# A change to a kernel

A Trainium2 kernel in raw Bass for eight cores. Each change is traced through the code before it is run; then its result is given, and at the end why.

## The inputs

From the reference program:

~~~python
kernel_name = 'mk_vit_tower_cls_d1_tok_img1024_r4_9a590f'
~~~

The reference program's inputs, by name, type and shape, before any split over the cores:

~~~text
x: float32 [16, 512, 256, 4]
cls_tok: float32 [1, 1, 256]
L0_tok_weight: float32 [256, 4]
L0_tok_weighted_sum: float32 [256, 256]
L0_attn_W_kv_down: float32 [256, 128]
L0_attn_W_k_up: float32 [128, 256]
L0_attn_W_v_up: float32 [128, 256]
L0_attn_W_q: float32 [256, 256]
L0_attn_W_q_rope: float32 [256, 32]
L0_attn_W_k_rope: float32 [128, 32]
L0_attn_W_o: float32 [256, 256]
L0_ffn_w_up: float32 [1024, 256]
L0_ffn_w_down: float32 [256, 1024]
~~~

## The kernel

This version passes the check below. Parts that the changes do not touch are left out, as marked.

~~~python
from contextlib import ExitStack
import concourse.bass as bass
from concourse import mybir
F32 = mybir.dt.float32
F32R = mybir.dt.float32r
BF16 = mybir.dt.bfloat16
ALU = mybir.AluOpType
ACT = mybir.ActivationFunctionType
AX_X = mybir.AxisListType.X
P = 128
LN_EPS = 1e-5
RMS_EPS = 1e-8
MASKED = -1e30
def constant_layout(head_count, tokens):
    widths = {"identity": P, "ones": P, "head_of": 2 * head_count, "causal": P, "fold": 64, "select": 2,
              "powers": 8, "rope": tokens}
    at, first = {}, 0
# ... lines 18 to 21 left out
def vit_tower_kernel(nc, x, cls_tok, tok_sum, tok_weight, w_kv_down, w_k_up, w_v_up, w_q,
                     w_q_rope, w_k_rope, w_o, w_ffn_up, w_ffn_down, constants, out):
    B, _, PAIRS, KT, PT = x.shape
    T = PAIRS * PT
# ... lines 26 to 29 left out
    FF = w_ffn_up.shape[1]
    H = 16
# ... lines 32 to 34 left out
    GT = FF // P
# ... lines 36 to 38 left out
    HT = H // FT
# ... lines 40 to 46 left out
    RING = 2
# ... lines 48 to 52 left out
    GU = GT // 2
# ... lines 54 to 58 left out
    PT_AT = {0: (0, 0), 1: (1, 0), 3: (1, 3 * P), 2: (2, 0)}
# ... lines 60 to 63 left out
    P_RING = GH + 1
    ctx = ExitStack()
    with ctx:
# ... lines 67 to 70 left out
        bank = [ctx.enter_context(nc.psum_tensor(f"bank{n}", [P, 512], F32)) for n in range(8)]
        const = sb("const", [P, n_const])
        def table(name):
            first, width = at[name]
            return const[:, first:first + width]
        ident = table("identity")
        ones = table("ones")
# ... lines 78 to 102 left out
        h = sb("h", [P, B, TT, D])
# ... lines 104 to 114 left out
        prod = sb("prod", [P, T])
# ... lines 116 to 121 left out
        probs_room = sb("probs_room", [P, P_RING * PW + below_width])
        probs_T = probs_room[:, 0:P_RING * PW].rearrange("p (s n) -> p s n", n=PW)
        oT = sb("oT", [P, NG, T])
        g_first = P_RING * PW - 2 * RING * T
        g_sq = probs_room[:, g_first:g_first + RING * T].rearrange("p (s n) -> p s n", n=T)
        g_sb = probs_room[:, g_first + RING * T:g_first + 2 * RING * T].rearrange("p (s n) -> p s n", n=T)
        late_x = probs_room[:, KT * D:KT * D + XU * T].rearrange("p (u j n) -> p u j n", u=XU, j=2)
# ... lines 129 to 135 stand in the diff
        moments_next = sb("moments_next", [P, TT, 2])
        col = sb("col", [P, 2, TT])
        base = sb("base", [P, 2, TT])
        root = sb("root", [P, 2, TT])
        base_next = sb("base_next", [P, 1, TT])
        root_next = sb("root_next", [P, 1, TT])
        neg_s0 = sb("neg_s0", [P, 2, TT, H])
# ... lines 143 to 152 left out
        assert FT * FF == GT * D == XU * T
# ... lines 154 to 168 left out
        cls_base, cls_root, base_ffn, root_ffn, col_ffn = (
# ... lines 170 to 199 left out
        filled = [sem(f"bank{n}_filled") for n in range(8)]
        drained = [sem(f"bank{n}_drained") for n in range(8)]
# ... lines 202 to 218 left out
        s_g_sum = sem("g_squares_summed")
        s_g_sq = sem("g_squares_ready")
        s_down = sem("down_used")
        s_out = sem("out_rows_ready")
        s_base = sem("power_base_ready")
# ... lines 224 to 248 left out
        parts = [
            {"front": 0, "schedule": SCHEDULE_0},
            {"attend": 0, "front": 1, "schedule": slots_of(f=F_SLOTS, n=N_SLOTS, u=U_SLOTS[0])},
            {"attend": 1, "back": 0, "schedule": slots_of(u=U_SLOTS[1], b=B_SLOTS[0], B=B_SLOTS[1])},
# ... lines 253 to 255 left out
        for which, chunks in (("f", F_CHUNKS), ("n", F_CHUNKS), ("b", B_CHUNKS), ("B", B_CHUNKS),
# ... lines 257 to 260 left out
        EARLY = PAIRS * XU - 1
        na = [sum("attend" in q for q in parts[:k]) for k in range(len(parts) + 1)]
        nf = [sum("front" in q for q in parts[:k]) for k in range(len(parts) + 1)]
        bank_of, fill_of, read_of, before = {}, {}, {}, {}
        fills, reads = [0] * 8, [0] * 8
        def place(unit, n, own_fill=True):
            bank_of[unit], before[unit] = n, reads[n]
# ... lines 268 to 274 stand in the diff
            turn[banks] += 1
        beside_attention = [False]
        def place_filler(unit):
            place_in_turn(unit, FILLERS if beside_attention[0] else ANY)
        def place_half(unit, p):
            if beside_attention[0]:
                place_in_turn(unit, FILLERS)
            else:
                place(unit, 6 + p)
# ... lines 284 to 295 left out
        def place_back(k, p):
            for i in (2 * p, 2 * p + 1):
                place_filler(("oTok", k, i))
# ... lines 299 to 301 left out
            place_filler(("fT1", k, p))
            count_up("features", "fT1", k, p)
            yield
            place_filler(("y", k, p))
# ... lines 306 to 308 left out
                count_up("rows", "normed", k, i)
            yield
            place_filler(("fT2", k, p))
            count_up("features", "fT2", k, p)
            yield
        def place_ffn(image):
            for m in range(G_CHUNKS):
# ... lines 316 to 327 stand in the diff
            for n in range(PAIRS * XU + 1):
                if n and (n - 1) % XU == 0:
                    place_half(("h", k, (n - 1) // XU), (n - 1) // XU)
                yield
            place_filler(("fT0", k, 0))
            count_up("features", "fT0", k, 0)
            yield
            yield
            place_filler(("fT0", k, 1))
            count_up("features", "fT0", k, 1)
            yield
            for unit in (("c", k), ("q", k, 0), ("rot", k), ("k", k, 0), ("rope", k), ("q", k, 1),
                         ("k", k, 1)):
                place_filler(unit)
                yield
            place_filler(("s0", k))
            for _ in range(S0_PIECES):
                yield
            for p in range(PAIRS):
                place_filler(("v", k, p))
# ... lines 348 to 384 left out
        def steps_of(k):
            first = H * attended.index(k)
# ... lines 387 to 408 left out
        for k, part in enumerate(parts):
# ... lines 410 to 412 left out
            if "attend" in part:
                for g in range(NG):
                    place(("o", k, g), 7, own_fill=False)
# ... lines 416 to 422 left out
        def full(*unit):
            return filled[bank_of[unit]], fill_of[unit]
        def read(*unit):
            return drained[bank_of[unit]], read_of[unit]
        def of(*unit):
            return bank[bank_of[unit]]
        def weight_part(n):
            return slice(n * n_w // W_CHUNKS, (n + 1) * n_w // W_CHUNKS)
        def ternary_part(n):
            return slice(n * TERNARY_WIDTH, (n + 1) * TERNARY_WIDTH)
        def tokens_done(k, u):
            p, n = divmod(u, XU)
            if n == XU - 1:
                return full("h", k, p)
            return s_tok_used, (PAIRS * nf[k] + p) * (XU - 1) + n + 1
        def down_done(u):
            (image, p), n = divmod(u // GU, PAIRS), u % GU
            if n == GU - 1:
# ... lines 441 to 450 stand in the diff
                       "e": ffn(1), "w": weights(), "c": cls(), "u": ternary(), "t": cls_row()}
            for k, part in enumerate(parts):
                def slots(part=part, k=k):
                    for slot in range(3 * len(steps_of(k))):
                        for which in part["schedule"][slot]:
                            next(fillers[which])
                        yield
# ... lines 458 to 465 left out
        def ring_of(k):
            return 2 * RING if k == 0 else RING
        def xT(half, k, u):
            n = u % ring_of(k)
            return xT_halves[half][:, n, :] if n < RING else (q_stack, k_stack)[half][:, GH + n, :]
# ... lines 471 to 480 left out
        with nc.Block() as block:
            @block.sync
            def _(sp):
# ... lines 484 to 497 left out
                def load_stack(image, j):
                    t, first = divmod(2 * j, HT)
                    slot = 2 * (j % GH)
                    for w, stack in ((0, q_stack), (1, k_stack)):
                        rows = scratch[image, w, t].rearrange("r p n -> (r p) n") \
                            .rearrange("(rows j) n -> rows j n", j=HT)
                        sp.dma_start(stack[0:CONTENT, slot:slot + 2, :].bitcast(F32),
                                     rows[:, first:first + 2, :]).then_inc(s_stack[j % GH], 16)
# ... lines 506 to 518 left out
                def project(k, image, t):
                    for w, name in ((0, "q"), (1, "k")):
                        sp.wait_ge(*read(name, k, t))
# ... lines 522 to 544 left out
                def next_pair(k, j):
                    last = j - GH if j >= GH else j + H // 2 - GH
                    sp.wait_ge(*full("sT", k, 2 * last + 1, 2))
# ... lines 548 to 554 left out
                sp.wait_ge(*read("rope", 0))
# ... lines 556 to 578 left out
                sp.wait_ge(*read("rope", 1))
# ... lines 580 to 602 left out
                sp.wait_ge(s_stored, 16 * B + 16 * PAIRS * B)
                for t in range(FT):
                    sp.wait_ge(s_scratch[t], 16 * 4 * B)
            @block.gpsimd
            def _(pool):
                nc.gpsimd.memset(warm[:, :], 0.0).then_inc(s_warm, 1)
                pool.wait_ge(s_tok_in, 32)
                for d in range(DIN // 2, DIN):
                    nc.gpsimd.tensor_tensor(tok_prod[:, FT * d:FT * (d + 1), :], sum_T,
                                            weight_all[:, d:d + 1, :].broadcast_to([P, FT, D]),
                                            ALU.mult).then_inc(s_tok_prod[1], 1)
                def raise_base(base, root, rows, cols, *norm):
                    pool.wait_ge(s_base, raises[norm])
                    nc.gpsimd.tensor_tensor(root[0:rows, :, cols], base[0:rows, :, cols],
                                            powers[0:rows, :, cols], ALU.pow).then_inc(s_root, 1)
                def attend(k, image, slot):
                    for step in steps_of(k):
                        at = step - LAG - 1
                        if head_at(at):
                            for u in range(1, 3):
                                pool.wait_ge(*read("sT", *head_at(at), u))
                            for tiles in DIAGONAL:
                                first, last = (512 * PT_AT[j][0] + PT_AT[j][1] for j in tiles)
                                pair = probs_T[:, at % P_RING, first:2 * last - first].rearrange(
# ... lines 627 to 652 left out
                def cls():
# ... lines 654 to 661 left out
                    pool.wait_ge(*full("cls", 3))
# ... lines 663 to 687 left out
                def front(k, image):
                    for n in range(F_CHUNKS):
                        if n in (PAIRS * XU - 2, PAIRS * XU + 1):
                            p = int(n > PAIRS * XU)
                            cols = slice(2 * p, 2 * p + 2)
# ... lines 693 to 699 left out
                def back(k, image, p):
                    pool.wait_ge(s_p0, na[k])
                    pool.wait_ge(s_ternary, WEIGHTS * TERNARY_STEPS)
                    for i in (2 * p, 2 * p + 1):
                        nc.gpsimd.tensor_tensor(
# ... lines 705 to 707 left out
                            ALU.mult).then_inc(s_p0v0, 1)
                        yield
                    yield
                    raise_base(base, root, P, slice(2 * p, 2 * p + 2), "norm", k, p)
                    yield
                    yield
                    yield
                def ffn(image):
                    for m in range(G_CHUNKS):
# ... lines 717 to 734 stand in the diff
            def _(act):
                def copy(dst, src):
                    return nc.scalar.activation(dst, src, ACT.Copy)
                def load(dst, src, semaphore):
                    act.dma_start(dst, src).then_inc(semaphore, 16)
                def load_rope(j):
# ... lines 741 to 745 left out
                def attend(k, image, slot):
                    for step in steps_of(k):
                        head = head_at(step - LAG)
                        def exponentials(u):
# ... lines 750 to 752 left out
                            act.wait_ge(*full("sT", *head, u))
                            nc.scalar.activation(
                                probs_T[:, at % P_RING, 512 * u:512 * u + n], of("sT", *head, u)[:, 0:n], ACT.Exp,
                                scale=SCALE).then_inc(drained[bank_of[("sT", *head, u)]], 1)
# ... lines 757 to 759 left out
                        if pair_at(step):
                            m = (step - 3) // 2
                            if m >= 2:
                                act.wait_ge(*full("sT", *head_at(2 * m - 3), 2))
                            unit = ("m", *pair_at(step))
                            act.wait_ge(*full(*unit))
                            copy(q_cross[parts[unit[1]]["attend"]][2 * DR:CROSS, m % 2, :],
                                 of(*unit)[2 * DR:CROSS, :]
                                 ).then_inc(drained[bank_of[unit]], 1)
# ... lines 769 to 778 left out
                        if head_at(at) and at % GH == GH - 1:
                            now, hd = head_at(at)
                            act.wait_ge(s_pv, (at + 1) // GH)
                            if hd == GH - 1 and "back" in parts[now]:
                                for i in range(TT):
                                    act.wait_ge(*full("oTok", now, i))
                            copy(oT[:, hd // GH, :], bank[7][:, :]).then_inc(drained[7], 1)
# ... lines 786 to 809 left out
                def features_hi(k, stage, p, halves=(fT_hi, fT_lo)):
                    act.wait_ge(*full(stage, k, p))
                    copy(halves[0][:, :, p * PT:(p + 1) * PT],
                         of(stage, k, p)[:, :].rearrange("p (f n) -> p f n", f=FT)).then_inc(s_fT_hi, 1)
# ... lines 814 to 822 left out
                def ffn(image):
                    for m in range(G_CHUNKS):
                        if m < PAIRS * GU:
                            unit, u = ("g", image, *divmod(m, GU)), PAIRS * GU * image + m
                            act.wait_ge(*full(*unit))
                            if u >= RING:
                                act.wait_ge(s_g_split, u - RING + 1)
                            nc.scalar.activation(g_sb[:, m % RING, :], of(*unit)[:, :], ACT.Gelu
                                                 ).then_inc(drained[bank_of[unit]], 1)
                            act.wait_ge(*read(*unit))
                            if u >= RING:
                                act.wait_ge(*squares_summed(u - RING))
                            nc.scalar.activation(g_sq[:, m % RING, :], g_sb[:, m % RING, :], ACT.Square
                                                 ).then_inc(s_g_sq, 1)
                        yield
                def front(k, image):
                    def take_h(p):
                        act.wait_ge(*full("h", k, p))
                        copy(h[:, image, 2 * p:2 * p + 2, :].rearrange("p i n -> p (i n)"),
                             of("h", k, p)[:, :]).then_inc(drained[bank_of[("h", k, p)]], 1)
# ... lines 843 to 865 left out
                    act.wait_ge(*full("c", k))
                    copy(cT_hi, of("c", k)[:, :]).then_inc(s_half, 1)
# ... lines 868 to 871 left out
                    def half(name, w, t):
                        act.wait_ge(*full(name, k, t))
                        copy(qk[:, w, 0, t, :], of(name, k, t)[:, :]).then_inc(s_half, 1)
# ... lines 875 to 883 left out
                    act.wait_ge(*full("rope", k))
                    copy(rope[:, 0, :], of("rope", k)[0:2 * DR, :]).then_inc(s_half, 1)
# ... lines 886 to 890 left out
                    if k == 0:
                        act.wait_ge(*read("rope", 0))
# ... lines 893 to 898 left out
                    for u in range(PAIRS):
                        act.wait_ge(*full("v", k, u))
# ... lines 901 to 905 left out
                        last.then_inc(drained[bank_of[("v", k, u)]], 1)
# ... lines 907 to 909 left out
            def _(dve):
# ... lines 911 to 918 left out
                for d in range(DIN // 2):
                    nc.vector.tensor_tensor(tok_prod[:, FT * d:FT * (d + 1), :], sum_T,
                                            weight_all[:, d:d + 1, :].broadcast_to([P, FT, D]),
                                            ALU.mult).then_inc(s_tok_prod[0], 1)
# ... lines 923 to 932 left out
                def features_lo(k, stage, p, halves=(fT_hi, fT_lo)):
                    dve.wait_ge(s_fT_hi, counts[("features", stage, k, p)])
                    cols = slice(p * PT, (p + 1) * PT)
                    low(halves[1][:, :, cols], of(stage, k, p)[:, :].rearrange("p (f n) -> p f n", f=FT),
                        halves[0][:, :, cols]).then_inc(drained[bank_of[(stage, k, p)]], 1)
# ... lines 938 to 942 left out
                def norm_row(src, dst, rms, *norm):
# ... lines 944 to 953 left out
                    nc.vector.tensor_scalar(dst, src, mean, scale if rms else rstd,
                                            ALU.subtract, ALU.mult).then_inc(s_cls, 1)
                def take(n, dst, src):
                    dve.wait_ge(*full("cls", n))
                    nc.vector.tensor_copy(dst, src).then_inc(drained[bank_of[("cls", n)]], 1)
# ... lines 959 to 970 left out
                def cls():
# ... lines 972 to 983 left out
                    dve.wait_ge(*full("cls", 2))
# ... lines 985 to 994 left out
                    nc.vector.tensor_copy(k0_rope[:, :], tiny[:, 13:14].broadcast_to([P, H])
                                          ).then_inc(drained[bank_of[("cls", 2)]], 1)
                    yield
                    dve.wait_ge(*full("cls", 3))
                    nc.vector.tensor_copy(v0_all[:, :], of("cls", 3)[:, 0:D])
                    nc.vector.tensor_tensor(row[0:1, 0, :], of("cls", 3)[0:1, 256:256 + D], row[0:1, 0, :],
                                            ALU.add).then_inc(drained[bank_of[("cls", 3)]], 1)
                    yield
                def ternary():
                    width = FT * FF // ABS_STEPS
                    for w in range(WEIGHTS):
# ... lines 1006 to 1014 left out
                        dve.wait_ge(*full("total", w))
                        nc.vector.reduce_sum(tiny[:, w:w + 1], of("total", w)[:, 0:ABS_STEPS], AX_X
                                             ).then_inc(drained[bank_of[("total", w)]], 1)
                        dve.wait_ge(*read("total", w))
                        link(nc.vector.tensor_scalar(tiny[:, 2 + w:3 + w], tiny[:, w:w + 1],
                                                     1.0 / (D * FF), 0.5, ALU.mult, ALU.mult))
                        nc.vector.tensor_scalar(tiny[:, 4 + w:5 + w], tiny[:, 2 + w:3 + w], -1.0, None,
                                                ALU.mult).then_inc(s_bounds, 1)
# ... lines 1023 to 1031 left out
                def cls_row():
                    dve.wait_ge(*read("cls", 3))
# ... lines 1034 to 1036 left out
                    dve.wait_ge(*read("cls", 4))
# ... lines 1038 to 1040 left out
                    dve.wait_ge(*full("cls", 5))
                    nc.vector.reduce_sum(tiny[:, 48:56], of("cls", 5)[:, 0:2 * GT].rearrange(
                        "p (g c) -> p g c", c=2), AX_X).then_inc(drained[bank_of[("cls", 5)]], 1)
                    dve.wait_ge(*read("cls", 5))
                    nc.vector.engine_nop().then_inc(s_cls, 1)
# ... lines 1046 to 1052 left out
                    dve.wait_ge(*full("cls", 6))
# ... lines 1054 to 1060 left out
                    nc.vector.reciprocal(tiny[0:1, 2:3], tiny[0:1, 1:2]
                                         ).then_inc(drained[bank_of[("cls", 6)]], 1)
                    yield
                    dve.wait_ge(*read("cls", 6))
                    dve.wait_ge(*full("cls", 7))
                    nc.vector.scalar_tensor_tensor(
                        out=row[0:1, 1, :], in0=of("cls", 7)[0:1, 0:D], scalar=tiny[0:1, 2:3],
                        in1=row[0:1, 0, :], op0=ALU.mult, op1=ALU.add
                        ).then_inc(drained[bank_of[("cls", 7)]], 1)
                    dve.wait_ge(*read("cls", 7))
                    nc.vector.engine_nop().then_inc(s_cls_row, 1)
# ... lines 1072 to 1076 left out
                def attend(k, image, slot):
                    if nf[k]:
                        dve.wait_ge(*read("s0", k - 1))
                    for step in steps_of(k):
                        hd = step % H
                        for u, tiles in enumerate(((2, 0), (3,))):
                            if head_at(step):
                                if u == 0 and hd % 2 == 0 and step >= 2:
                                    dve.wait_ge(s_shift, step // 2)
                                dve.wait_ge(*full("s", k, hd, u))
# ... lines 1087 to 1091 left out
                                last.then_inc(drained[bank_of[("s", k, hd, u)]], 1)
                            slot()
                        if head_at(step) and hd % 2:
                            both = slice(hd - 1, hd + 1)
                            dve.wait_ge(*full("s", k, hd, 2))
                            nc.vector.reduce_max(
                                row_max[:, :, 1:2], of("s", k, hd, 2)[:, :].rearrange("p (j n) -> p j n", j=2),
                                AX_X).then_inc(drained[bank_of[("s", k, hd, 2)]], 1)
                            for unit in ((hd - 1, 1), (hd, 0), (hd, 1), (hd, 2)):
                                dve.wait_ge(*read("s", k, *unit))
# ... lines 1102 to 1108 left out
                def back(k, image, p):
                    tiles = slice(2 * p, 2 * p + 2)
# ... lines 1111 to 1113 left out
                    for i in (2 * p, 2 * p + 1):
                        dve.wait_ge(*full("oTok", k, i))
# ... lines 1116 to 1120 left out
                        nc.vector.tensor_tensor(w, o[:, :, 0:HD], w, ALU.add
                                                ).then_inc(drained[bank_of[("oTok", k, i)]], 1)
                        dve.wait_ge(*read("oTok", k, i))
                        nc.vector.tensor_tensor(
                            rows[:, i, :].rearrange("p (n d) -> p n d", d=HD), w,
                            recip[:, i, :].unsqueeze(2).broadcast_to([P, H, HD]),
                            ALU.mult).then_inc(s_xn_b, 1)
# ... lines 1128 to 1130 left out
                    dve.wait_ge(*full("y", k, p))
                    sums = here[:, tiles, :].rearrange("p i n -> p (i n)")
                    nc.vector.tensor_tensor(sums, of("y", k, p)[:, :], sums, ALU.add
                                            ).then_inc(drained[bank_of[("y", k, p)]], 1)
                    dve.wait_ge(*read("y", k, p))
                    moments_of((2 * p, 2 * p + 1), here, stats, moments)
                    var = moments[:, tiles, 1]
                    nc.vector.tensor_scalar(base[:, 0, tiles], var, 1.0, LN_EPS, ALU.mult, ALU.add)
                    nc.vector.tensor_scalar(base[:, 1, tiles], var, 1.0, 0.0, ALU.mult, ALU.add
                                            ).then_inc(s_base, 1)
                    yield
                    rms, scale, rstd = col[:, 0, tiles], col[:, 1, tiles], root[:, 0, tiles]
                    dve.wait_ge(s_root, raises[("norm", k, p)])
                    link(nc.vector.tensor_tensor(rms, rstd, root[:, 1, tiles], ALU.mult))
                    link(nc.vector.tensor_scalar(rms, rms, RMS_EPS, None, ALU.add))
                    link(nc.vector.reciprocal(rms, rms))
                    link(nc.vector.tensor_tensor(scale, rstd, rms, ALU.mult))
                    for i in (2 * p, 2 * p + 1):
                        norm(rows, here, moments, col[:, 1, :], i).then_inc(s_xn_b, 1)
                    yield
                    features_lo(k, "fT2", p, ffn_in[image])
                    yield
                def ffn(image):
                    for t in range(FT):
                        dve.wait_ge(s_scratch[t], 16 * 4 * B)
                    for m in range(G_CHUNKS):
                        if m in (GU + 2, PAIRS * GU + 2):
                            final(image, int(m > GU + 2))
                        if m < PAIRS * GU:
                            u = PAIRS * GU * image + m
                            dve.wait_ge(*read("g", image, *divmod(m, GU)))
                            if u >= G_RING:
                                dve.wait_ge(*down_done(u - G_RING))
                            g = g_sb[:, m % RING, :]
                            link(nc.vector.tensor_copy(g_hi[:, m % G_RING, :], g))
                            low(g_lo[:, m % G_RING, :], g, g_hi[:, m % G_RING, :]).then_inc(s_g_split, 1)
                        if m in (GU + 1, PAIRS * GU + 1):
# ... lines 1168 to 1174 stand in the diff
                            dve.wait_ge(*read("ss", image, p))
                            nc.vector.engine_nop().then_inc(s_base, 1)
                        yield
                def final(image, p):
                    tiles = slice(2 * p, 2 * p + 2)
                    rms, scale = col_ffn[:, 0, tiles], col_ffn[:, 1, tiles]
                    dve.wait_ge(s_root, raises[("ss", image, p)])
                    link(nc.vector.tensor_scalar(rms, root_ffn[:, 1, tiles], RMS_EPS, None, ALU.add))
                    link(nc.vector.reciprocal(scale, rms))
                    dve.wait_ge(*full("d", image, p))
                    for i in range(2):
                        last = nc.vector.scalar_tensor_tensor(
                            out=(xn, xn_next)[image][:, 2 * p + i, :],
                            in0=of("d", image, p)[:, i * D:i * D + D],
                            scalar=scale[:, i:i + 1], in1=h[:, image, 2 * p + i, :],
                            op0=ALU.mult, op1=ALU.add)
                    last.then_inc(drained[bank_of[("d", image, p)]], 1)
                    dve.wait_ge(*read("d", image, p))
                    nc.vector.engine_nop().then_inc(s_out, 1)
                def front(k, image):
                    done = PAIRS * XU * nf[k]
                    def moments_next_of(p):
                        tiles = slice(2 * p, 2 * p + 2)
                        dve.wait_ge(*read("h", k, p))
                        moments_of((2 * p, 2 * p + 1), h[:, image], stats_next, moments_next)
                        nc.vector.tensor_scalar(base_next[:, 0, tiles], moments_next[:, tiles, 1], 1.0,
                                                LN_EPS, ALU.mult, ALU.add).then_inc(s_base_next, 1)
# ... lines 1202 to 1228 left out
                    def half(unit, dst, src, hi):
                        halves[0] += 1
                        dve.wait_ge(s_half, halves[0])
                        low(dst, src, hi).then_inc(drained[bank_of[unit]], 1)
# ... lines 1233 to 1240 left out
                    dve.wait_ge(*full("rot", k))
                    nc.vector.tensor_tensor(prod[:, :], of("rot", k)[:, :], table("rope"),
                                            ALU.mult).then_inc(drained[bank_of[("rot", k)]], 1)
# ... lines 1244 to 1254 left out
                    dve.wait_ge(*full("s0", k))
# ... lines 1256 to 1258 left out
                    nc.vector.tensor_tensor(neg_s0[:, image, :, :], neg_s0[:, image, :, :], s0[:, :, 1, :],
                                            ALU.subtract).then_inc(drained[bank_of[("s0", k)]], 1)
# ... lines 1261 to 1265 left out
            def _(pe):
                fT = (fT_hi, fT_lo)
                cT = (cT_hi, cT_lo)
                def claim(*unit):
                    if before[unit] > 0:
                        pe.wait_ge(drained[bank_of[unit]], before[unit])
                    return bank[bank_of[unit]]
                def product(dst, pairs, lows=0, lows_ready=()):
                    for n, (lhsT, rhs) in enumerate(pairs):
                        if n == len(pairs) - lows:
                            for ready in lows_ready:
                                pe.wait_ge(*ready)
                        last = nc.tensor.matmul(dst, lhsT, rhs, start=n == 0, stop=n == len(pairs) - 1)
                    return last
                def fill(unit, dst, pairs, *lows):
                    product(dst, pairs, *lows).then_inc(filled[bank_of[unit]], 1)
# ... lines 1282 to 1286 left out
                def transpose_features(k, stage, p, rows, ready, count):
                    dst = claim(stage, k, p)
                    for j in range(2):
                        i = 2 * p + j
                        pe.wait_ge(ready, count(i))
                        for f in range(FT):
                            at_col = f * PT + j * P
                            last = nc.tensor.transpose(dst[:, at_col:at_col + P],
                                                       rows[:, i, f * P:f * P + P], ident)
                    last.then_inc(filled[bank_of[(stage, k, p)]], 1)
                def scores(k, hd, u):
# ... lines 1298 to 1306 left out
                    for n, (i, at_slot, c) in enumerate(products):
                        nc.tensor.matmul(dst[:, c:c + P * (i + 1)], q_stack[0:ROWS, at_slot, i * P:i * P + P],
                                         k_stack[0:ROWS, at_slot, 0:P * (i + 1)], start=n == 0, stop=False,
                                         skip_group_check=True)
# ... lines 1311 to 1317 left out
                    last.then_inc(filled[bank_of[("s", k, hd, u)]], 1)
                def shift_rows(k, m):
# ... lines 1320 to 1325 left out
                    last.then_inc(filled[bank_of[("m", k, m)]], 1)
                def transposed_scores(k, hd, u):
# ... lines 1328 to 1332 left out
                    if u == 0 and hd % 2 == 0:
                        pe.wait_ge(*read("m", k, hd // 2))
                    dst = claim("sT", k, hd, u)
                    tiles = [j for j in (0, 3, 1, 2) if PT_AT[j][0] == u]
                    for j in tiles:
                        c, n = PT_AT[j][1], T - j * P
                        keys = slice(j * P, j * P + P)
                        nc.tensor.matmul(dst[:, c:c + n], k_stack[0:ROWS, slot, keys],
                                         q_stack[0:ROWS, slot, j * P:T],
                                         start=j == tiles[0], stop=False,
                                         skip_group_check=True)
# ... lines 1344 to 1346 left out
                    last.then_inc(filled[bank_of[("sT", k, hd, u)]], 1)
# ... lines 1348 to 1360 left out
                def attend(k, image, slot):
                    for step in steps_of(k):
# ... lines 1363 to 1374 left out
                        if last_head and last_head[1] % GH == GH - 1:
                            part, hd = last_head
                            if hd == GH - 1:
                                for u in range(2):
                                    pe.wait_ge(*read("v", part - 1, u))
# ... lines 1380 to 1389 left out
                def row_to_columns(n, ready):
# ... lines 1391 to 1394 left out
                    last.then_inc(filled[bank_of[("cls", n)]], 1)
# ... lines 1396 to 1398 left out
                def cls():
# ... lines 1400 to 1404 left out
                    pe.wait_ge(*read("cls", 0))
# ... lines 1406 to 1411 left out
                    pe.wait_ge(*read("cls", 1))
# ... lines 1413 to 1421 left out
                    pe.wait_ge(*read("cls", 2))
# ... lines 1423 to 1436 left out
                def cls_row():
# ... lines 1438 to 1446 left out
                    last.then_inc(filled[bank_of[("cls", 5)]], 1)
# ... lines 1448 to 1455 left out
                    last.then_inc(filled[bank_of[("cls", 6)]], 1)
                    yield
                    pe.wait_ge(*read("cls", 6))
# ... lines 1459 to 1461 left out
                    last.then_inc(filled[bank_of[("cls", 7)]], 1)
                    yield
                def back(k, image, p):
                    rows = (xn, xn_next)[image]
                    pe.wait_ge(*read("o", k - 1, NG - 1))
                    for i in (2 * p, 2 * p + 1):
# ... lines 1468 to 1471 left out
                        last.then_inc(filled[bank_of[("oTok", k, i)]], 1)
# ... lines 1473 to 1484 left out
                    last.then_inc(filled[bank_of[("y", k, p)]], 1)
# ... lines 1486 to 1490 left out
                def ffn(image):
                    halves = ffn_in[image]
                    def up(p, n):
                        if n == 0:
                            pe.wait_ge(s_fT_hi, counts[("features", "fT2", 2 + image, p)])
                        dst = claim("g", image, p, n)
                        for j in range(2):
                            ft = 2 * n + j
                            last = product(dst[:, j * PT:j * PT + PT],
                                           [(up_T[:, f, ft * P:ft * P + P],
                                             halves[c][:, f, p * PT:p * PT + PT])
                                            for c in range(2) for f in range(FT)],
                                           FT, [read("fT2", 2 + image, p)] if n + j == 0 else ())
                        last.then_inc(filled[bank_of[("g", image, p, n)]], 1)
                    def down(m):
                        p, n = divmod(m, GU)
                        pe.wait_ge(s_g_split, PAIRS * GU * image + m + 1)
                        dst = claim("d", image, p) if n == 0 else of("d", image, p)
                        for j in range(2):
                            for i in range(2):
                                at_col = j * PT + i * P
                                for c, data in enumerate((g_hi, g_lo)):
                                    last = nc.tensor.matmul(
                                        dst[:, i * D:i * D + D], data[:, m % G_RING, at_col:at_col + P],
# ... lines 1515 to 1542 stand in the diff
                        p, n = divmod(u, XU)
                        unit = PAIRS * XU * nf[k] + u
                        own_weights = k == 0 and p == 0
                        dst = claim("h", k, p) if n == 0 else of("h", k, p)
                        for c, (data, w) in enumerate(((0, tok_hi), (0, tok_lo), (1, tok_hi))):
                            if c < 2 and own_weights:
                                pe.wait_ge((s_tok_hi, s_tok_lo)[c], n + 1)
                            if c != 1:
                                pe.wait_ge((s_xT_hi, s_xT_lo)[data], unit + 1)
                            for j in range(2):
                                for i in range(2):
                                    at_col = j * PT + i * P
                                    last = nc.tensor.matmul(
                                        dst[:, i * D:i * D + D], xT(data, k, u)[:, at_col:at_col + P],
                                        w[:, 2 * n + j, :], start=n + j + i + c == 0,
                                        stop=n == XU - 1 and j == 1 and c == 2, skip_group_check=True)
                        last.then_inc(filled[bank_of[("h", k, p)]] if n == XU - 1 else s_tok_used, 1)
# ... lines 1560 to 1589 left out
                    pe.wait_ge(*read("rot", k))
# ... lines 1591 to 1596 left out
                    for t in range(FT):
                        pe.wait_ge(*read("q", k, t))
                    if k == 0:
                        pe.wait_ge(*read("cls", 2))
                    dst = claim("s0", k)
                    for i in range(TT):
# ... lines 1603 to 1613 left out
                        if i == TT - 1:
                            last.then_inc(filled[bank_of[("s0", k)]], 1)
                        yield
                    for u in range(PAIRS):
# ... lines 1618 to 1623 left out
                        last.then_inc(filled[bank_of[("v", k, u)]], 1)
# ... lines 1625 to 1631 left out
def shape_constants(head_count, tokens, head_dim, rope_dim):
# ... lines 1633 to 1635 left out
    def put(name, value):
        first, n = at[name]
# ... lines 1638 to 1696 left out
~~~

## The check

Each version is built for the chip and then run in the instruction-level simulator with its race detector on. The run must end, and the outputs must be finite and agree with the reference within bounds. A version can fail by a data race, a semaphore race, a deadlock, NaN or inf, wrong values, a read of memory that it has not written, or a refusal by the build. The simulator fills memory that was never written with NaN and refuses most reads of bytes that still belong to an earlier tile.

## Change 1, to the kernel above

~~~diff
--- before.py
+++ after.py
@@ -129,7 +129,6 @@
         g_halves = qk[:, :, :, :, :].rearrange("p w a t n -> p (w a t) n")
         g_hi = g_halves[:, 0:G_RING, :]
         g_lo = g_halves[:, G_RING:2 * G_RING, :]
-        g_acc = prod
         stats = sb("stats", [P, TT, 6])
         moments = sb("moments", [P, TT, 2])
         stats_next = sb("stats_next", [P, TT, 6])
@@ -268,7 +267,8 @@
             fills[n] += own_fill
             reads[n] += 1
             fill_of[unit], read_of[unit] = fills[n], reads[n]
-        SCORES, PROBS, FILLERS, ANY = (0, 1, 6), (2, 3), (4, 5), (0, 1, 2, 3, 4, 5)
+        SCORES, PROBS, FILLERS, ANY = (0, 1, 6), (2, 3), (4, 5), (0, 1, 2, 3, 4)
+        SQUARES = 5
         turn = dict.fromkeys((SCORES, PROBS, FILLERS, ANY), 0)
         def place_in_turn(unit, banks):
             place(unit, banks[turn[banks] % len(banks)])
@@ -316,12 +316,12 @@
                 if m < PAIRS * GU:
                     place_filler(("g", image, *divmod(m, GU)))
                 if m == PAIRS * GU + 1:
-                    place_filler(("ss", image, 1))
                     place_raise("ss", image, 1)
+                if 1 <= m < PAIRS * GU + 1 and (m - 1) % GU == 0:
+                    place(("ss", image, (m - 1) // GU), SQUARES)
                 if 2 <= m < PAIRS * GU + 2 and (m - 2) % GU == 0:
                     place_half(("d", image, (m - 2) // GU), (m - 2) // GU)
                 if m == GU + 1:
-                    place_filler(("ss", image, 0))
                     place_raise("ss", image, 0)
                 yield
         def place_front(k):
@@ -441,10 +441,10 @@
                 return full("d", image, p)
             return s_down, (PAIRS * image + p) * (GU - 1) + n + 1
         def squares_summed(u):
-            pair, n = divmod(u, GU)
-            return s_g_sum, pair * (GU - 1) + max(n, 1)
-        def summed_by_pool(image, p):
-            return GU - 1 if (image, p) == (B - 1, PAIRS - 1) else GU
+            (image, p), n = divmod(u // GU, PAIRS), u % GU
+            if n == GU - 1:
+                return full("ss", image, p)
+            return s_g_sum, (PAIRS * image + p) * (GU - 1) + n + 1
         def run_parts(attend, front, back, ffn, weights, cls, ternary, cls_row):
             fillers = {"f": front(0, 0), "n": front(1, 1), "b": back(2, 0, 0), "B": back(2, 0, 1),
                        "d": back(3, 1, 0), "D": back(3, 1, 1), "g": ffn(0),
@@ -717,18 +717,6 @@
                         if m in (GU + 1, PAIRS * GU + 1):
                             p = int(m > GU + 1)
                             raise_base(base_ffn, root_ffn, P, slice(2 * p, 2 * p + 2), "ss", image, p)
-                        if m < PAIRS * GU and 0 < m % GU < summed_by_pool(image, m // GU):
-                            (p, n), u = divmod(m, GU), PAIRS * GU * image + m
-                            pool.wait_ge(s_g_sq, u + 1)
-                            if n == 1:
-                                if p or image:
-                                    pool.wait_ge(*full("ss", image - (p == 0), 1 - p))
-                                nc.gpsimd.tensor_tensor(g_acc[:, :], g_sq[:, (m - 1) % RING, :],
-                                                        g_sq[:, m % RING, :], ALU.add).then_inc(s_g_sum, 1)
-                            else:
-                                pool.wait_ge(*squares_summed(u - 1))
-                                nc.gpsimd.tensor_tensor(g_acc[:, :], g_acc[:, :], g_sq[:, m % RING, :],
-                                                        ALU.add).then_inc(s_g_sum, 1)
                         yield
                 run_parts(attend, front, back, ffn, weights, cls, ternary, cls_row)
             @block.scalar
@@ -1168,7 +1156,8 @@
                             p = int(m > GU + 1)
                             tiles = slice(2 * p, 2 * p + 2)
                             dve.wait_ge(*full("ss", image, p))
-                            ss = of("ss", image, p)[:, 0:2]
+                            first = PAIRS * (PAIRS * image + p)
+                            ss = of("ss", image, p)[:, first:first + 2]
                             nc.vector.tensor_scalar(base_ffn[:, 0, tiles], ss, 1.0, 1.0, ALU.mult, ALU.add)
                             nc.vector.tensor_scalar(base_ffn[:, 1, tiles], ss, 1.0 / FF, None, ALU.mult
                                                     ).then_inc(drained[bank_of[("ss", image, p)]], 1)
@@ -1515,28 +1504,28 @@
                                         down_T[:, 2 * n + j, :], start=n + j + i + c == 0,
                                         stop=n == GU - 1 and j + c == 2, skip_group_check=True)
                         last.then_inc(filled[bank_of[("d", image, p)]] if n == GU - 1 else s_down, 1)
-                    def sum_squares(p):
-                        first_unit, n = GU * (PAIRS * image + p), summed_by_pool(image, p)
-                        pe.wait_ge(*squares_summed(first_unit + n - 1))
-                        if n < GU:
-                            pe.wait_ge(s_g_sq, first_unit + GU)
-                        dst = claim("ss", image, p)
+                    def sum_squares(m):
+                        p, n = divmod(m, GU)
+                        pe.wait_ge(s_g_sq, PAIRS * GU * image + m + 1)
+                        first_of_all = m == 0 and image == 0
+                        dst = claim("ss", image, p) if first_of_all else of("ss", image, p)
+                        first = PAIRS * (PAIRS * image + p)
                         for i in range(2):
-                            last = product(dst[:, i:i + 1],
-                                           [(squares[:, j * PT + i * P:j * PT + i * P + P], ones[:, 0:1])
-                                            for squares in (g_acc, g_sq[:, (GU - 1) % RING, :])[:1 + GU - n]
-                                            for j in range(2)])
-                        last.then_inc(filled[bank_of[("ss", image, p)]], 1)
+                            for j in range(2):
+                                at_col = j * PT + i * P
+                                last = nc.tensor.matmul(
+                                    dst[:, first + i:first + i + 1], g_sq[:, m % RING, at_col:at_col + P],
+                                    ones[:, 0:1], start=first_of_all and i + j == 0,
+                                    stop=n == GU - 1 and j == 1, skip_group_check=True)
+                        last.then_inc(filled[bank_of[("ss", image, p)]] if n == GU - 1 else s_g_sum, 1)
                     pe.wait_ge(s_ternary, WEIGHTS * TERNARY_STEPS)
                     for m in range(G_CHUNKS):
                         if m < PAIRS * GU:
                             up(*divmod(m, GU))
-                        if m == PAIRS * GU + 1:
-                            sum_squares(1)
                         if 2 <= m < PAIRS * GU + 2:
                             down(m - 2)
-                        if m == GU + 1:
-                            sum_squares(0)
+                        if 1 <= m < PAIRS * GU + 1:
+                            sum_squares(m - 1)
                         yield
                 def front(k, image):
                     def tokens(u):
~~~

### Trace

**Step 1. The hunks in order.**
1. The alias `g_acc = prod` goes; `prod` itself stays.
2. `ANY` loses bank 5, `SQUARES = 5` is new, and `FILLERS` stays `(4, 5)`.
3. `place_ffn`: both `ss` units of an image move from the filler rotation to bank 5, placed at m = 1 and m = GU+1.
4. `squares_summed` is recounted over `s_g_sum` and `filled` of `ss`; `summed_by_pool` goes.
5. GpSimd's running additions into `g_acc` go.
6. VectorE reads columns `first:first+2` in place of `0:2`.
7. PE's `sum_squares` now runs per chunk, accumulating into bank 5. It claims the bank once, and one `start` serves all images.

**Step 2. Removed alias.** Is `g_acc` still read? Its readers were the GpSimd block and the old `sum_squares`, both removed. `summed_by_pool` has no printed user left. The waits `pool.wait_ge(*full("ss", ...))` and `pool.wait_ge(s_g_sq, ...)` guarded only the removed additions. Left-out lines cannot be checked.

**Step 3. Semaphore values.** PE increments `s_g_sum` for n = 0..GU-2 and `filled[5]` for n = GU-1. For image 0, p = 0, u = 0, the wait is `0*(GU-1)+1 = 1`, the first increment. For p = 1, n = 0, it is `GU-1+1 = GU`, the first increment after GU-1 earlier ones. For image 1, p = 1, n = GU-2, it is `3(GU-1)+GU-1 = 4(GU-1)`, the total. The n = GU-1 chunk uses `full("ss", image, p)`. Every printed increment of `s_g_sum` is now on PE, and PE matmuls complete in program order. The count is consistent.

**Step 4. Ring reuse and deadlock.** ScalarE at chunk u waits `squares_summed(u - RING)` with RING = 2. PE issues that sum in its iteration u-1, where it needs `s_g_sq >= u-1`, which is ScalarE's chunk u-2. So ScalarE at u needs PE at u-1, which needs ScalarE at u-2: no cycle. Ahead of that sum, `down(u-3)` needs `s_g_split >= u-2`, VectorE's chunk u-3. VectorE at m = GU+1 waits for `ss` 0, filled by PE at m = GU. PE never waits for VectorE's `ss` drain after the first claim. No deadlock is visible in this loop.

**Step 5. Accumulation bits.** Does one `start` suffice? The first matmul, m = 0, image 0, i = j = 0, has `start=True` and clears the written bits of the whole bank over all four quadrants. Column 0 is overwritten; column 1 (i = 1, j = 0) finds a clear bit and overwrites, then j = 1 adds. Columns for (image, p) begin at 0, 2, 4, 6 with PAIRS = 2, so they are disjoint. p = 1 begins on clear column 2. The Trainium skill's PSUM page names this idiom: `first_mm` on the first group only, with disjoint columns. The arithmetic holds provided nothing else starts a group in bank 5 between the images.

**Step 6. Other tenants of bank 5.** `FILLERS` still contains 5, but `place_filler` uses it only when `beside_attention[0]` is true. The printed attending parts are 1 and 2, and their printed schedules name no `g` or `e`. The final parts' lines are left out, as is the line that sets the flag. `claim("ss", 0, 0)` waits for `before`, so earlier filler reads of bank 5 are done. No overwrite by another unit can be shown.

**Step 7. Operands.** `g_sq[:, m % RING, ...]` as stationary and `ones[:, 0:1]` as moving operand already appeared together in the old `sum_squares`. The output is a two-dimensional PSUM slice of one column on 128 partitions. VectorE reads two fp32 columns of PSUM, `[P, 2]`, into `base_ffn[:, 0, tiles]`, also `[P, 2]`. These fit.

**Step 8. VectorE's read against PE's next write in bank 5.** What orders VectorE's reading of `ss` 0 against PE's squares for pair 1? Previously each `ss` unit was claimed, so a PE write to its bank waited for the earlier drain.

Now VectorE, at m = GU+1, executes `dve.wait_ge(*full("ss", image, p))` with p = 0 and two `tensor_scalar` reads of bank 5. PE fills `ss` 0 in iteration m = GU through `sum_squares(GU-1)`. In iteration GU+1, PE runs `up(1, 1)`, `down(GU-1)` and then `sum_squares(GU)`, which writes columns 2 and 3 of bank 5, all 128 partitions.

The PE waits before that write are:
- the claim of `g`, a drain by ScalarE;
- `s_g_split >= GU` in `down(GU-1)`, VectorE's chunk GU-1;
- `s_g_sq >= GU+1`, ScalarE's chunk GU, which needs `s_g_split >= GU-1`.

VectorE's `ss` read comes after its split of chunk GU+1, whose increment is `s_g_split = GU+2`. None of these waits follows the read. `dst = claim(...) if first_of_all else of(...)` takes the plain branch, so `drained[5]` is not awaited.

**Step 9. Length of the window.** PE iteration GU+2 has `down(GU)` waiting for `s_g_split >= GU+1`, still before the read. Iteration GU+3 waits for GU+2, the split just before the read. Of these `s_g_split` waits, the first that follows the read on VectorE's queue is that of iteration GU+4, for GU+3. So `s_g_split` alone orders none of `sum_squares(GU)`, `(GU+1)` and `(GU+2)` against the read.

VectorE's read also becomes ready near that time: its split of chunk GU+1 depends on `up(1, 1)` of the same PE iteration GU+1, after which PE goes on to bank 5. The pattern can recur for image 1's pair 0, and between image 0's pair 1 and image 1's first chunk unless left-out schedule lines separate them.

**Step 10. Do disjoint columns save it?** The bytes differ, columns 0–1 against 2–3. The Trainium skill's PSUM page states that two engines on one bank and quadrant at once collide, disjoint columns included, and that guarding must be by bank. Both accesses cover all four quadrants. Byte disjointness therefore gives no protection.

**Step 11. Weighing.** Counts, the ring, accumulation bits and operand shapes close on printed lines. The deadlock risk from the shorter `ANY` rotation stays low. The remaining fault is the unordered PE write and VectorE read of bank 5 across neighbouring pairs, present on every schedule as a missing order. Some doubt remains over whether the check compares banks or only bytes and timing. The forecast is a PSUM bank conflict reported as a race.

Verdict before the run: it fails with a data race (chance of passing: 33 in 100).

### Result

The version failed with a data race.

~~~text
PsumBankConflict: PSUM bank conflict (core 0): DVE READ(bank5) and the earlier PE WRITE(bank5) both use PSUM bank 5, partitions 0-31, and nothing orders them: the earlier instruction is PE instruction #1313 and engine DVE is only synchronized with PE instructions through #1301.
Prior Instruction I-3567 :  PE Matmult out=[dt.float32@bank5_set+3:[[512, 128], [1, 1]]] in=[dt.float32@const_set+128:[[1002, 128], [1, 1]], dt.float32@probs_room_set+4736:[[6656, 128], [1, 128]]] start_tensor_calc=False stop_tensor_calc=False tile_size=(128, 128) tile_position=(0, 0)  update:S[g_squares_summed]++1
Current Instruction I-1624 : DVE TensorScalarPtr wait:S[bank5_filled]>=14 out=[dt.float32@const_set+368:[[1002, 128], [1, 2]]] in=[dt.float32@bank5_set:[[512, 128], [1, 2]], 1, 1] op0=AluOpType.mult reverse0=False op1=AluOpType.add reverse1=False apply_transpose=False is_tensor_scalar_addr=False is_scalar_tensor_tensor=False is_tensor_tensor_scan=False negate_second_output=False 
~~~

## Trying a fix

Step 8 of the trace found it. The earlier write, PE #1313 to `bank5_set+3`, is the last matmul of `sum_squares(GU)`; the later read, DVE `TensorScalarPtr` after `bank5_filled>=14`, takes `ss` 0. Every first chunk of a pair gets its claim, the next image's included.

~~~diff
--- before.py
+++ after.py
@@ -1509,5 +1509,5 @@
                         pe.wait_ge(s_g_sq, PAIRS * GU * image + m + 1)
                         first_of_all = m == 0 and image == 0
-                        dst = claim("ss", image, p) if first_of_all else of("ss", image, p)
+                        dst = claim("ss", image, p) if n == 0 else of("ss", image, p)
                         first = PAIRS * (PAIRS * image + p)
                         for i in range(2):
~~~

Each pair now waits for the `drained[5]` count of the previous pair's read, while `start` stays on `first_of_all`, so no bits are cleared. The new risk is a cycle: VectorE reads after its split of chunk GU+1, which needs `up(1, 1)` and likely at most `down(GU-1)`, both issued before `sum_squares(GU)` on PE. That closes. Left-out schedule lines, which could interleave images or place another tenant in bank 5, keep some doubt. Chance of passing: 86 in 100.

The patched version passed the check.

The run confirms that claiming at each pair's `n == 0` supplies the missing order. It tested no other schedule, and the patched version was not run on a chip. The patch cures the fault and keeps shared bank 5, the disjoint columns and the single `start`. It gives up the overlap of a new pair's first squares with VectorE's read. The forecast's `down(GU-1)` bound guessed at the left-out `G_RING`. No other printed place needs mending.

## Why change 1 failed

The rule is to guard PSUM by bank and quadrant, not by address. It comes from the Trainium skill's PSUM page, and the message applies it. Before the change, `sum_squares` claimed the bank of each `ss` unit, so no pair's squares entered a bank before its earlier reader had drained it. On a chip, an actual overlap raises `PSUM_COLLISION` and can corrupt the read, even at disjoint columns.

The trace in hindsight. The forecast was right. Step 8 decided it, and step 10 ruled out disjoint columns as a defence. The result settles step 11's doubt over "whether the check compares banks or only bytes and timing": it reports the bank.

Step 9 named three possible chunks. The gap of 12 PE instructions in the message fits the first: eight matmuls of `down(GU-1)` and four of `sum_squares(GU)` follow `up(1, 1)`. Step 9's recurrences, image 1's pair 0 and the passage between images, were not reported in the failing run. The patched version orders them too, because it claims at every pair's `n == 0`. Step 6 rested partly on left-out schedule lines, as it said.

To carry over. When several accumulation groups are packed into disjoint columns of one PSUM bank and the claim is kept only for the first, check that, where the groups share a quadrant, each later group's matmuls are ordered against the other engine's read of the earlier group: either their first matmul waits for the read, or the read waits for all of them. Separate columns do not replace that order.
